# A change to a kernel

A Trainium2 kernel in Tile. Each change is traced through the code before it is run; then its result is given, and at the end why.

## The inputs

From the reference program:

~~~python
kernel_name = 'mk_sandwich_d2_jaxref_r8_b8f403'
~~~

The reference program's inputs, by name, type and shape:

~~~text
L0_attn_x: float32 [4, 1024, 128]
L0_attn_W_in: float32 [512, 128]
L0_attn_conv_w: float32 [256, 1, 3]
L0_attn_conv_b: float32 [256]
L0_attn_W_xproj: float32 [40, 256]
L0_attn_W_dt: float32 [256, 8]
L0_attn_b_dt: float32 [256]
L0_attn_A_log: float32 [256, 16]
L0_attn_D: float32 [256]
L0_attn_W_out: float32 [128, 256]
L0_ffn_gate_w: float32 [8, 128]
L0_ffn_W1: float32 [8, 128, 512]
L0_ffn_b1: float32 [8, 512]
L0_ffn_W2: float32 [8, 512, 128]
L0_ffn_b2: float32 [8, 128]
L0_ffn_sW1: float32 [128, 512]
L0_ffn_sb1: float32 [512]
L0_ffn_sW2: float32 [512, 128]
L0_ffn_sb2: float32 [128]
L1_attn_Wq: float32 [128, 512]
L1_attn_Wkv: float32 [128, 1024]
L1_attn_Wout: float32 [512, 128]
L1_attn_lambda_q1: float32 [32]
L1_attn_lambda_k1: float32 [32]
L1_attn_lambda_q2: float32 [32]
L1_attn_lambda_k2: float32 [32]
L1_attn_gamma: float32 [64]
L1_ffn_ln1_w: float32 [128]
L1_ffn_ln1_b: float32 [128]
L1_ffn_ln2_w: float32 [128]
L1_ffn_ln2_b: float32 [128]
L1_ffn_smha_sim: float32 [128, 8]
L1_ffn_smha_gates: float32 [8]
L1_ffn_q_proj: float32 [8, 128, 128]
L1_ffn_k_proj: float32 [8, 128, 128]
L1_ffn_v_proj: float32 [8, 128, 128]
L1_ffn_o_proj: float32 [8, 128, 128]
L1_ffn_moe_sim: float32 [128, 8]
L1_ffn_moe_gates: float32 [8]
L1_ffn_w1: float32 [8, 128, 128]
L1_ffn_w2: float32 [8, 128, 128]
~~~

## The kernel

This version passes the check below.

~~~python
import math
from contextlib import ExitStack
import concourse.bass as bass
import concourse.tile as tile
from concourse import mybir
from concourse._compat import with_exitstack
from concourse.masks import make_causal_mask, make_identity
F32 = mybir.dt.float32
AF = mybir.ActivationFunctionType
ALU = mybir.AluOpType
AX = mybir.AxisListType
PSUM = bass.MemoryType.PSUM
DRAM = bass.MemoryType.DRAM
P = 128
B, T, C = 4, 1024, 128
NB = T // P
HALF = 512
LN_EPS = 1e-5
NS, DTR, DE = 16, 8, 256
NPROJ = DTR + 2 * NS
E, FF = 8, 512
NK = FF // P
H, HD = 8, 32
LAMBDA_INIT = 0.8 - 0.6 * math.exp(-0.3 * 1)
RMS_EPS = 1e-8
V_CW, V_CB, V_BDT, V_D, V_A = 0, 3, 4, 5, 6
NV = V_A + NS
def bc(ap, shape):
    return ap.unsqueeze(len(shape) - 1).to_broadcast(shape)
@with_exitstack
def model_kernel(ctx: ExitStack, tc: tile.TileContext, a: dict, out: bass.AP, phases: int = 4):
    nc = tc.nc
    const = ctx.enter_context(tc.tile_pool(name="const", bufs=1))
    small = ctx.enter_context(tc.tile_pool(name="small", bufs=3))
    x_d = a["x"].rearrange("b (n p) c -> b p n c", p=P)
    out_d = out.rearrange("b (n p) c -> b p n c", p=P)
    xs = [const.tile([P, NB, C], F32, name=f"x{b}") for b in range(B)]
    nc.sync.dma_start(xs[0], x_d[0])
    wa = tc.alloc_tile_pool(name="wa", bufs=1, side="right")
    def load(pool, name, shape, src, eng):
        t = pool.tile(shape, F32, name=name)
        eng.dma_start(t, src)
        return t
    vec = load(wa, "vec", [P, 2, NV], a["vec"].rearrange("(h p) v -> p h v", p=P), nc.scalar)
    w_in = load(wa, "w_in", [P, 2 * DE * 1], a["w_in"][:, 0 : 2 * DE], nc.scalar)
    w_x = load(wa, "w_x", [P, 2, NPROJ], a["w_x"].rearrange("(h p) r -> p h r", p=P), nc.scalar)
    w_dt = load(wa, "w_dt", [DTR, DE], a["w_dt"], nc.scalar)
    w_o = load(wa, "w_o", [P, 2, C], a["w_o"].rearrange("(h p) c -> p h c", p=P), nc.scalar)
    for b in range(1, B):
        nc.sync.dma_start(xs[b], x_d[b])
    gate_w = load(wa, "gate_w", [P, E], a["gate_w"], nc.sync)
    b1 = load(wa, "b1", [P, (E + 1) * NK], a["b1"], nc.sync)
    b2 = load(wa, "b2", [E + 1, C], a["b2"], nc.sync)
    w1 = wa.tile([P, E + 1, FF], F32, name="w1")
    w2 = wa.tile([P, E + 1, NK, C], F32, name="w2")
    nc.sync.dma_start(w1[:, 0:E, :], a["w1"].rearrange("e c f -> c e f"))
    nc.sync.dma_start(w1[:, E, :], a["sw1"])
    nc.sync.dma_start(w2[:, 0:E, :, :], a["w2"].rearrange("e (k p) c -> p e k c", p=P))
    nc.sync.dma_start(w2[:, E, :, :], a["sw2"].rearrange("(k p) c -> p k c", p=P))
    ident = const.tile([P, P], F32, name="ident")
    make_identity(nc, ident)
    eps = const.tile([P, 1], F32, name="eps")
    nc.vector.memset(eps, LN_EPS)
    before = const.tile([P, E, E], F32, name="before")
    nc.vector.memset(before, 0.0)
    for e in range(1, E):
        nc.vector.memset(before[:, e, 0:e], 1.0)
    sel = const.tile([E + 1, E, P], F32, name="sel")
    nc.vector.tensor_copy(sel, bc(ident[0 : E + 1, 0:E], [E + 1, E, P]))
    def ln_stats(src, n):
        st = small.tile([P, NB, 6], F32, name="ln_st")
        mv = small.tile([P, NB, 2], F32, name="ln_mv")
        for i in range(n):
            nc.vector.bn_stats(st[:, i, :], src[:, i, :])
            nc.vector.bn_aggr(mv[:, i, :], st[:, i, :])
        sd = small.tile([P, NB], F32, name="ln_sd")
        nc.scalar.activation(sd[:, 0:n], mv[:, 0:n, 1], AF.Sqrt, bias=eps)
        rs = small.tile([P, NB], F32, name="ln_rs")
        nc.vector.reciprocal(rs[:, 0:n], sd[:, 0:n])
        return mv, rs
    def layernorm(dst, src, n):
        mv, rs = ln_stats(src, n)
        for i in range(n):
            nc.vector.tensor_scalar(
                dst[:, i, :], src[:, i, :], mv[:, i, 0:1], rs[:, i : i + 1], ALU.subtract, ALU.mult
            )
    def add_layernorm(dst, src, n, pool):
        y = pool.tile([P, n, C], F32, name="ln_y")
        layernorm(y, src, n)
        nc.vector.tensor_tensor(dst, dst, y, ALU.add)
    def transpose_blocks(dst, src, n, pool, tag):
        for g in range(0, n, 4):
            ps = pool.tile([P, HALF], F32, name="tr_ps", tag=tag)
            m = min(4, n - g)
            for i in range(m):
                nc.tensor.transpose(ps[:, i * P : (i + 1) * P], src[:, g + i, :], ident)
            nc.scalar.copy(dst[:, g * P : (g + m) * P], ps[:, 0 : m * P])
    def top2(dst, v, n, pool):
        shape = [P, n, E, E]
        other = v.unsqueeze(2).to_broadcast(shape)
        own = v.unsqueeze(3).to_broadcast(shape)
        gt = pool.tile(shape, F32, name="t2_gt")
        eq = pool.tile(shape, F32, name="t2_eq")
        nc.vector.tensor_tensor(gt, other, own, ALU.is_gt)
        nc.vector.tensor_tensor(eq, other, own, ALU.is_equal)
        nc.vector.tensor_tensor(eq, eq, before.unsqueeze(1).to_broadcast(shape), ALU.mult)
        nc.vector.tensor_tensor(gt, gt, eq, ALU.add)
        rank = pool.tile([P, n, E], F32, name="t2_rank")
        nc.vector.tensor_reduce(rank, gt, AX.X, ALU.add)
        nc.vector.tensor_single_scalar(dst, rank, 2.0, ALU.is_lt)
    def normalized(dst, w, n, pool):
        s = pool.tile([P, n], F32, name="nm_s")
        nc.vector.tensor_reduce(s, w, AX.X, ALU.add)
        r = pool.tile([P, n], F32, name="nm_r")
        nc.vector.reciprocal(r, s)
        nc.vector.tensor_tensor(dst, w, bc(r, [P, n, E]), ALU.mult)
    with ExitStack() as ph:
        p1 = ph.enter_context(tc.tile_pool(name="m1", bufs=1))
        p2 = ph.enter_context(tc.tile_pool(name="m2", bufs=2))
        ps = ph.enter_context(tc.tile_pool(name="m_ps", bufs=4, space=PSUM))
        ps_y = ph.enter_context(tc.tile_pool(name="m_psy", bufs=1, space=PSUM))
        dr = ph.enter_context(tc.tile_pool(name="m_dram", bufs=2, space=DRAM))
        neg_a = wa.tile([P, 2, NS], F32, name="neg_a")
        nc.scalar.activation(neg_a, vec[:, :, V_A : V_A + NS], AF.Exp)
        nc.vector.tensor_scalar_mul(neg_a, neg_a, -1.0)
        for b in range(B):
            xn = p1.tile([P, NB, C], F32, name="m_xn")
            layernorm(xn, xs[b], NB)
            xnT = p1.tile([P, T], F32, name="m_xnT")
            transpose_blocks(xnT, xn, NB, ps, "mps")
            u = p1.tile([P, 2, T + 2], F32, name="m_u")
            nc.gpsimd.memset(u[:, :, 0:1], 0.0)
            nc.gpsimd.memset(u[:, :, T + 1 : T + 2], 0.0)
            zs = p2.tile([P, 2, T], F32, name="m_zs")
            for j in range(4):
                for h in range(2):
                    cols = slice(h * HALF, (h + 1) * HALF)
                    pp = ps.tile([P, HALF], F32, name="m_pp", tag="mps")
                    nc.tensor.matmul(pp, w_in[:, j * P : (j + 1) * P], xnT[:, cols], start=True, stop=True)
                    if j < 2:
                        nc.vector.tensor_copy(u[:, j, 1 + h * HALF : 1 + (h + 1) * HALF], pp)
                    else:
                        nc.scalar.activation(zs[:, j - 2, cols], pp, AF.Silu)
            uc = p2.tile([P, 2, T], F32, name="m_uc")
            for j in range(2):
                cv = p2.tile([P, T], F32, name="m_cv", tag="m_tmp")
                nc.vector.tensor_scalar_mul(cv, u[:, j, 0:T], vec[:, j, V_CW : V_CW + 1])
                for k in range(1, 3):
                    nc.vector.scalar_tensor_tensor(
                        cv, u[:, j, k : k + T], vec[:, j, V_CW + k : V_CW + k + 1], cv, ALU.mult, ALU.add
                    )
                nc.scalar.activation(uc[:, j, :], cv, AF.Silu, bias=vec[:, j, V_CB : V_CB + 1])
            proj = p1.tile([NPROJ, T], F32, name="m_proj")
            for h in range(2):
                cols = slice(h * HALF, (h + 1) * HALF)
                pp = ps.tile([P, HALF], F32, name="m_pp", tag="mps")
                for j in range(2):
                    nc.tensor.matmul(pp[0:NPROJ, :], w_x[:, j, :], uc[:, j, cols], start=j == 0, stop=j == 1)
                nc.scalar.copy(proj[:, cols], pp[0:NPROJ, :])
            bc_d = dr.tile([NPROJ, T], F32, name="m_bcd")
            nc.sync.dma_start(bc_d, proj)
            delta = p2.tile([P, 2, T], F32, name="m_delta")
            du = p2.tile([P, 2, T], F32, name="m_du")
            for j in range(2):
                ex = p2.tile([P, T], F32, name="m_ex", tag="m_tmp")
                lg = p2.tile([P, T], F32, name="m_lg", tag="m_lg", bufs=1)
                bdt = vec[:, j, V_BDT : V_BDT + 1]
                for h in range(2):
                    cols = slice(h * HALF, (h + 1) * HALF)
                    pp = ps.tile([P, HALF], F32, name="m_pp", tag="mps")
                    nc.tensor.matmul(pp, w_dt[:, j * P : (j + 1) * P], proj[0:DTR, cols], start=True, stop=True)
                    nc.scalar.activation(ex[:, cols], pp, AF.Abs, bias=bdt)
                    nc.vector.tensor_scalar(delta[:, j, cols], pp, bdt, 0.0, ALU.add, ALU.max)
                nc.scalar.activation(ex, ex, AF.Exp, scale=-1.0)
                nc.scalar.activation(lg, ex, AF.Ln, bias=1.0)
                nc.vector.tensor_tensor(delta[:, j, :], delta[:, j, :], lg, ALU.add)
                nc.vector.tensor_scalar(lg, ex, 1.0, -1.0, ALU.add, ALU.add)
                nc.vector.tensor_tensor(ex, ex, lg, ALU.subtract)
                nc.vector.tensor_tensor(delta[:, j, :], delta[:, j, :], ex, ALU.add)
                nc.vector.tensor_tensor(du[:, j, :], delta[:, j, :], uc[:, j, :], ALU.mult)
            y_ps = [ps_y.tile([P, T], F32, name=f"m_y{j}") for j in range(2)]
            for n in range(NS):
                bt = p2.tile([P, T], F32, name="m_bt")
                nc.sync.dma_start(bt, bc_d[DTR + n, :].partition_broadcast(P))
                ct = p2.tile([P, T], F32, name="m_ct")
                nc.sync.dma_start(ct, bc_d[DTR + NS + n, :].partition_broadcast(P))
                for j in range(2):
                    da = p2.tile([P, T], F32, name="m_da")
                    nc.scalar.activation(da, delta[:, j, :], AF.Exp, scale=neg_a[:, j, n : n + 1])
                    hb = p2.tile([P, T], F32, name="m_hb")
                    nc.vector.tensor_tensor(hb, du[:, j, :], bt, ALU.mult)
                    hh = p2.tile([P, T], F32, name="m_hh")
                    nc.vector.tensor_tensor_scan(hh, da, hb, 0.0, ALU.mult, ALU.add)
                    nc.vector.tensor_tensor(hb, hh, ct, ALU.mult)
                    for h in range(2):
                        cols = slice(h * HALF, (h + 1) * HALF)
                        nc.tensor.matmul(y_ps[j][:, cols], ident, hb[:, cols], start=n == 0, stop=n == NS - 1)
            y = uc
            for j in range(2):
                nc.vector.scalar_tensor_tensor(
                    y[:, j, :], uc[:, j, :], vec[:, j, V_D : V_D + 1], y_ps[j], ALU.mult, ALU.add
                )
                nc.vector.tensor_tensor(y[:, j, :], y[:, j, :], zs[:, j, :], ALU.mult)
            for g in range(2):
                po = ps.tile([P, 4, C], F32, name="m_po", tag="mps")
                for i in range(4):
                    t0 = (g * 4 + i) * P
                    for j in range(2):
                        nc.tensor.matmul(po[:, i, :], y[:, j, t0 : t0 + P], w_o[:, j, :], start=j == 0, stop=j == 1)
                add_layernorm(xs[b][:, g * 4 : g * 4 + 4, :], po, 4, small)
    wb = ctx.enter_context(tc.tile_pool(name="wb", bufs=1, reuse_waits="tile"))
    w_q = load(wb, "w_q", [P, 2 * H * HD], a["w_q"], nc.sync)
    w_kv = load(wb, "w_kv", [P, 4 * H * HD], a["w_kv"], nc.sync)
    w_out = load(wb, "w_out", [P, 4, C], a["w_out"].rearrange("(k p) c -> p k c", p=P), nc.sync)
    lams = load(wb, "lams", [P, 4, HD], a["lams"].partition_broadcast(P).rearrange("p (k d) -> p k d", k=4), nc.sync)
    gam = load(wb, "gam", [P, 1], a["gam"].unsqueeze(1), nc.sync)
    lnw = load(wb, "lnw", [P, 4, C], a["lnw"].partition_broadcast(P).rearrange("p (k d) -> p k d", k=4), nc.sync)
    sims = load(wb, "sims", [P, 2 * E], a["sims"], nc.sync)
    gates = load(wb, "gates", [P, 2 * E], a["gates"].partition_broadcast(P), nc.sync)
    ew = {}
    for nm in ("q_proj", "k_proj", "v_proj", "o_proj", "e_w1", "e_w2"):
        ew[nm] = load(wb, nm, [P, E, P], a[nm].rearrange("e c h -> c e h"), nc.sync)
    def expert_bcast(combT, e, cols, pool, tag):
        k = combT.shape[0]
        bp = pool.tile([P, HALF], F32, name="eb_ps", tag=tag)
        nc.tensor.matmul(bp, sel[0:k, e, :], combT[:, cols], start=True, stop=True)
        return bp
    def comb_transpose(dst, src, k, pool, tag):
        for g in range(2):
            tp = pool.tile([P, HALF], F32, name="ct_ps", tag=tag)
            for i in range(4):
                nc.tensor.transpose(tp[0:k, i * P : (i + 1) * P], src[:, g * 4 + i, :], ident)
            nc.scalar.copy(dst[:, g * HALF : (g + 1) * HALF], tp[0:k, :])
    with ExitStack() as ph:
        p1 = ph.enter_context(tc.tile_pool(name="f1", bufs=1))
        p2 = ph.enter_context(tc.tile_pool(name="f2", bufs=2))
        p3 = ph.enter_context(tc.tile_pool(name="f3", bufs=3))
        ps_h = ph.enter_context(tc.tile_pool(name="f_psh", bufs=3, space=PSUM))
        ps_b = ph.enter_context(tc.tile_pool(name="f_psb", bufs=2, space=PSUM))
        ps_y = ph.enter_context(tc.tile_pool(name="f_psy", bufs=2, space=PSUM))
        ps_t = ph.enter_context(tc.tile_pool(name="f_pst", bufs=1, space=PSUM))
        for b in range(B if phases > 1 else 0):
            xn = p2.tile([P, NB, C], F32, name="f_xn")
            layernorm(xn, xs[b], NB)
            xnT = p2.tile([P, T], F32, name="f_xnT")
            transpose_blocks(xnT, xn, NB, ps_t, "fpt")
            lg = ps_t.tile([P, NB, E], F32, name="f_lg", tag="fpt")
            for i in range(NB):
                nc.tensor.matmul(lg[:, i, :], xnT[:, i * P : (i + 1) * P], gate_w, start=True, stop=True)
            mx = p1.tile([P, NB], F32, name="f_mx")
            nc.vector.tensor_reduce(mx, lg, AX.X, ALU.max)
            pr = p1.tile([P, NB, E], F32, name="f_pr")
            nc.vector.tensor_tensor(pr, lg, bc(mx, [P, NB, E]), ALU.subtract)
            nc.scalar.activation(pr, pr, AF.Exp)
            s2 = p1.tile([P, NB, E], F32, name="f_s2")
            top2(s2, pr, NB, p1)
            nc.vector.tensor_tensor(pr, pr, s2, ALU.mult)
            comb = p1.tile([P, NB, E + 1], F32, name="f_comb")
            nc.vector.memset(comb[:, :, E : E + 1], 1.0)
            normalized(comb[:, :, 0:E], pr, NB, p1)
            combT = p2.tile([E + 1, T], F32, name="f_combT")
            comb_transpose(combT, comb, E + 1, ps_t, "fpt")
            for h in range(2):
                cols = slice(h * HALF, (h + 1) * HALF)
                yp = ps_y.tile([P, HALF], F32, name="f_yp")
                nc.tensor.matmul(yp, b2, combT[:, cols], start=True, stop=False)
                def up(e):
                    ht = p3.tile([P, NK, HALF], F32, name="f_ht")
                    for k in range(NK):
                        hp = ps_h.tile([P, HALF], F32, name="f_hp")
                        nc.tensor.matmul(hp, w1[:, e, k * P : (k + 1) * P], xnT[:, cols], start=True, stop=True)
                        i = e * NK + k
                        nc.scalar.activation(ht[:, k, :], hp, AF.Gelu, bias=b1[:, i : i + 1])
                    if e < E:
                        bp = expert_bcast(combT, e, cols, ps_b, "fpb")
                        nc.vector.tensor_tensor(ht, ht, bp.unsqueeze(1).to_broadcast([P, NK, HALF]), ALU.mult)
                    return ht
                ht = up(0)
                for e in range(E + 1):
                    nxt = up(e + 1) if e < E else None
                    for k in range(NK):
                        nc.tensor.matmul(
                            yp, w2[:, e, k, :], ht[:, k, :], start=False, stop=e == E and k == NK - 1
                        )
                    ht = nxt
                yT = p2.tile([P, 4, P], F32, name="f_yT")
                nc.vector.tensor_copy(yT.rearrange("p a c -> p (a c)"), yp)
                tp = ps_t.tile([P, 4, C], F32, name="f_tp", tag="fpt")
                for i in range(4):
                    nc.tensor.transpose(tp[:, i, :], yT[:, i, :], ident)
                add_layernorm(xs[b][:, h * 4 : h * 4 + 4, :], tp, 4, small)
    wa.release()
    with ExitStack() as ph:
        p1 = ph.enter_context(tc.tile_pool(name="d1", bufs=1))
        p2 = ph.enter_context(tc.tile_pool(name="d2", bufs=2))
        ps_s = ph.enter_context(tc.tile_pool(name="d_pss", bufs=3, space=PSUM))
        ps_t = ph.enter_context(tc.tile_pool(name="d_pst", bufs=1, space=PSUM))
        ps_v = ph.enter_context(tc.tile_pool(name="d_psv", bufs=1, space=PSUM))
        lm = p1.tile([P, 2, HD], F32, name="d_lm")
        nc.vector.tensor_tensor(lm, lams[:, 0:4:2, :], lams[:, 1:4:2, :], ALU.mult)
        le = p1.tile([P, 2], F32, name="d_le")
        nc.vector.tensor_reduce(le, lm, AX.X, ALU.add)
        nc.scalar.activation(le, le, AF.Exp)
        nlam = p1.tile([P, 1], F32, name="d_nlam")
        nc.vector.tensor_tensor(nlam, le[:, 1:2], le[:, 0:1], ALU.subtract)
        nc.vector.tensor_scalar_add(nlam, nlam, -LAMBDA_INIT)
        rows = p1.tile([P, 4], F32, name="d_rows")
        nc.vector.memset(rows, 0.0)
        for r in range(4):
            nc.vector.memset(rows[r * HD : (r + 1) * HD, r : r + 1], 1.0)
        for k in range(4):
            nc.vector.tensor_scalar(w_out[:, k, :], w_out[:, k, :], gam, 1.0 - LAMBDA_INIT, ALU.mult, ALU.mult)
        for b in range(B if phases > 2 else 0):
            xn = p1.tile([P, NB, C], F32, name="d_xn")
            layernorm(xn, xs[b], NB)
            xnT = p1.tile([P, T], F32, name="d_xnT")
            transpose_blocks(xnT, xn, NB, ps_v, "dpv")
            qT = p1.tile([P, 4, T], F32, name="d_qT")
            kT = p1.tile([P, 4, T], F32, name="d_kT")
            for j in range(4):
                for h in range(2):
                    cols = slice(h * HALF, (h + 1) * HALF)
                    for dst, w, sc in ((qT, w_q, HD**-0.5), (kT, w_kv, 1.0)):
                        pp = ps_v.tile([P, HALF], F32, name="d_pp", tag="dpv")
                        nc.tensor.matmul(pp, w[:, j * P : (j + 1) * P], xnT[:, cols], start=True, stop=True)
                        nc.vector.tensor_scalar_mul(dst[:, j, cols], pp, sc)
            v = p1.tile([P, NB, 2 * H * HD], F32, name="d_v")
            for i in range(NB):
                pp = ps_v.tile([P, HALF], F32, name="d_pp", tag="dpv")
                nc.tensor.matmul(pp, xnT[:, i * P : (i + 1) * P], w_kv[:, 2 * H * HD :], start=True, stop=True)
                nc.scalar.copy(v[:, i, :], pp)
            oT = p1.tile([P, 4, T], F32, name="d_oT")
            r12 = p1.tile([P, NB, H, 2], F32, name="d_r12")
            def head_queries(h):
                qz = []
                for s in range(2):
                    j, r = (2 * h + s) // 4, (2 * h + s) % 4
                    t = p2.tile([P, T], F32, name="d_qz", bufs=4)
                    nc.scalar.mul(t, qT[:, j, :], rows[:, r : r + 1])
                    qz.append(t)
                return qz
            def scores(h, qb, qz):
                pe, se = [], small.tile([P, 2], F32, name="d_se", bufs=6)
                for s in range(2):
                    sp = ps_s.tile([P, T], F32, name="d_sp")
                    for c in range(2):
                        cols = slice(c * HALF, (c + 1) * HALF)
                        nc.tensor.matmul(
                            sp[:, cols],
                            qz[s][:, qb * P : (qb + 1) * P],
                            kT[:, h // 2, cols],
                            start=True,
                            stop=True,
                        )
                    m = small.tile([P, 1], F32, name="d_m", bufs=6)
                    nc.vector.tensor_reduce(m, sp, AX.X, ALU.max, negate=True)
                    pt = p2.tile([P, T], F32, name=f"d_pt{s}", tag=f"d_pt{s}", bufs=3 - s)
                    nc.scalar.activation(pt, sp, AF.Exp, bias=m, accum_out=se[:, s : s + 1])
                    pe.append(pt)
                rr = r12[:, qb, h, :]
                nc.vector.reciprocal(rr, se)
                cf = small.tile([P, 1], F32, name="d_cf", bufs=6)
                nc.vector.tensor_scalar(cf, rr[:, 1:2], se[:, 0:1], nlam, ALU.mult, ALU.mult)
                nc.vector.scalar_tensor_tensor(pe[0], pe[1], cf, pe[0], ALU.mult, ALU.add)
                return pe[0]
            def values(h, qb, pw, wT):
                qi = qb % 4
                for c in range(2):
                    tp = ps_t.tile([P, 4, P], F32, name="d_tp")
                    for i in range(4):
                        kb = c * 4 + i
                        nc.tensor.transpose(tp[:, i, :], pw[:, kb * P : (kb + 1) * P], ident)
                    nc.scalar.copy(wT[:, c * 4 : c * 4 + 4, qi * P : (qi + 1) * P], tp)
                if qi < 3:
                    return
                o0 = h % 2 * 64
                op = ps_v.tile([P, HALF], F32, name="d_op", tag="dpv")
                for kb in range(NB):
                    nc.tensor.matmul(
                        op[o0 : o0 + 64, :],
                        v[:, kb, h * 64 : (h + 1) * 64],
                        wT[:, kb, :],
                        start=kb == 0,
                        stop=kb == NB - 1,
                    )
                q0 = (qb - 3) * P
                nc.vector.tensor_copy(oT[o0 : o0 + 64, h // 2, q0 : q0 + HALF], op[o0 : o0 + 64, :])
            wait, wT = None, None
            for h in range(H):
                qz = head_queries(h)
                for qb in range(NB):
                    pw = scores(h, qb, qz)
                    if wait is not None:
                        values(*wait)
                    if qb % 4 == 0:
                        wT = p2.tile([P, NB, HALF], F32, name="d_wT")
                    wait = (h, qb, pw, wT)
            values(*wait)
            at = qT.rearrange("p j t -> p (j t)").rearrange("p (n h d) -> p n h d", h=H, d=2 * HD)
            ss = p1.tile([P, NB, H], F32, name="d_ss")
            for i in range(NB):
                tp = ps_v.tile([P, H, 2 * HD], F32, name="d_tp2", tag="dpv")
                for j in range(4):
                    nc.tensor.transpose(tp[:, 2 * j : 2 * j + 2, :].rearrange("p a c -> p (a c)"), oT[:, j, i * P : (i + 1) * P], ident)
                nc.vector.tensor_tensor(at[:, i, :, :], tp, bc(r12[:, i, :, 0], [P, H, 2 * HD]), ALU.mult)
                sq = p2.tile([P, H, 2 * HD], F32, name="d_sq", tag="d_pt1")
                nc.scalar.activation(sq, at[:, i, :, :], AF.Square)
                nc.vector.tensor_reduce(ss[:, i, :], sq, AX.X, ALU.add)
            nc.scalar.activation(ss, ss, AF.Sqrt, scale=1.0 / (2 * HD))
            nc.vector.tensor_scalar_add(ss, ss, RMS_EPS)
            rn = p1.tile([P, NB, H], F32, name="d_rn")
            nc.vector.reciprocal(rn, ss)
            aT = oT
            for i in range(NB):
                nc.vector.tensor_tensor(at[:, i, :, :], at[:, i, :, :], bc(rn[:, i, :], [P, H, 2 * HD]), ALU.mult)
                tp = ps_v.tile([P, 4, P], F32, name="d_tp3", tag="dpv")
                for j in range(4):
                    nc.tensor.transpose(tp[:, j, :], at[:, i, 2 * j : 2 * j + 2, :].rearrange("p a c -> p (a c)"), ident)
                nc.scalar.copy(aT[:, :, i * P : (i + 1) * P], tp)
            for g in range(2):
                po = ps_v.tile([P, 4, C], F32, name="d_po", tag="dpv")
                for i in range(4):
                    t0 = (g * 4 + i) * P
                    for j in range(4):
                        nc.tensor.matmul(po[:, i, :], aT[:, j, t0 : t0 + P], w_out[:, j, :], start=j == 0, stop=j == 3)
                add_layernorm(xs[b][:, g * 4 : g * 4 + 4, :], po, 4, small)
    with ExitStack() as ph:
        p1 = ph.enter_context(tc.tile_pool(name="r1", bufs=1))
        p2 = ph.enter_context(tc.tile_pool(name="r2", bufs=2))
        ps = ph.enter_context(tc.tile_pool(name="r_ps", bufs=4, space=PSUM))
        ps_2 = ph.enter_context(tc.tile_pool(name="r_ps2", bufs=2, space=PSUM))
        causal = p1.tile([P, P], F32, name="causal")
        make_causal_mask(nc, causal, mask_val=-3.0e38)
        ones = p1.tile([P, P], F32, name="ones")
        nc.vector.memset(ones, 1.0)
        sq = p1.tile([P, 2 * E], F32, name="r_sq")
        nc.vector.tensor_tensor(sq, sims, sims, ALU.mult)
        cs = ps.tile([P, 2 * E], F32, name="r_cs", tag="rps")
        nc.tensor.matmul(cs, ones, sq, start=True, stop=True)
        nc.scalar.activation(sq, cs, AF.Sqrt)
        nc.vector.tensor_scalar_max(sq, sq, 1e-12)
        rq = p1.tile([P, 2 * E], F32, name="r_rq")
        nc.vector.reciprocal(rq, sq)
        simn = p1.tile([P, 2 * E], F32, name="r_simn")
        nc.vector.tensor_tensor(simn, sims, rq, ALU.mult)
        nc.scalar.activation(gates, gates, AF.Sigmoid)
        def affine(t, k):
            for o, op in ((0, ALU.mult), (1, ALU.add)):
                w = lnw[:, k + o, :].unsqueeze(1).to_broadcast([P, NB, C])
                nc.vector.tensor_tensor(t, t, w, op)
        def gating(rw, nT, n, k):
            sq = p2.tile([P, NB, C], F32, name="g_sq", tag="r_big")
            nc.scalar.activation(sq, n, AF.Square)
            nn = p1.tile([P, NB], F32, name="g_nn")
            nc.vector.tensor_reduce(nn, sq, AX.X, ALU.add)
            nc.scalar.activation(nn, nn, AF.Sqrt)
            nc.vector.tensor_scalar_max(nn, nn, 1e-12)
            rn = p1.tile([P, NB], F32, name="g_rn")
            nc.vector.reciprocal(rn, nn)
            lp = ps.tile([P, NB, E], F32, name="g_lp", tag="rps")
            for i in range(NB):
                nc.tensor.matmul(lp[:, i, :], nT[:, i * P : (i + 1) * P], simn[:, k * E : (k + 1) * E], start=True, stop=True)
            l = p1.tile([P, NB, E], F32, name="g_l")
            nc.vector.tensor_tensor(l, lp, bc(rn, [P, NB, E]), ALU.mult)
            nc.vector.tensor_tensor(l, l, gates[:, k * E : (k + 1) * E].unsqueeze(1).to_broadcast([P, NB, E]), ALU.subtract)
            on = p1.tile([P, NB, E], F32, name="g_on")
            nc.vector.tensor_single_scalar(on, l, 0.0, ALU.is_gt)
            no = p1.tile([P, NB], F32, name="g_no")
            nc.vector.tensor_reduce(no, on, AX.X, ALU.max)
            nc.vector.tensor_single_scalar(no, no, 0.0, ALU.is_equal)
            t2 = p1.tile([P, NB, E], F32, name="g_t2")
            top2(t2, l, NB, p1)
            nc.vector.tensor_tensor(t2, t2, bc(no, [P, NB, E]), ALU.mult)
            nc.vector.tensor_tensor(on, on, t2, ALU.max)
            nc.vector.tensor_scalar_max(l, l, 0.0)
            nc.scalar.activation(l, l, AF.Exp)
            nc.vector.tensor_tensor(l, l, on, ALU.mult)
            normalized(rw, l, NB, p1)
        SC = P**-0.5
        for b in range(B if phases > 3 else 0):
            xin = p1.tile([P, NB, C], F32, name="r_xin", bufs=2)
            layernorm(xin, xs[b], NB)
            n1 = p1.tile([P, NB, C], F32, name="r_n", bufs=2)
            layernorm(n1, xin, NB)
            affine(n1, 0)
            nT = p1.tile([P, T], F32, name="r_nT", bufs=2)
            transpose_blocks(nT, n1, NB, ps, "rps")
            rw = p1.tile([P, NB, E], F32, name="r_rw", bufs=2)
            gating(rw, nT, n1, 0)
            def scaled_T(dst, src, i):
                sc = p2.tile([P, E, C], F32, name="r_sc", tag="r_big")
                nc.vector.tensor_tensor(
                    sc, src.unsqueeze(1).to_broadcast([P, E, C]), bc(rw[:, i, :], [P, E, C]), ALU.mult
                )
                tp = ps_2.tile([P, E, P], F32, name="r_tp", tag="rps2")
                for e in range(E):
                    nc.tensor.transpose(tp[:, e, :], sc[:, e, :], ident)
                nc.scalar.copy(dst, tp)
            nsT = p1.tile([P, E, T], F32, name="r_nsT")
            for i in range(NB):
                scaled_T(nsT[:, :, i * P : (i + 1) * P], n1[:, i, :], i)
            qkv = {}
            for nm in ("q_proj", "k_proj", "v_proj"):
                t = p1.tile([P, T], F32, name=f"r_{nm}")
                for h in range(2):
                    cols = slice(h * HALF, (h + 1) * HALF)
                    pp = ps.tile([P, HALF], F32, name="r_pp", tag="rps")
                    for e in range(E):
                        nc.tensor.matmul(pp, ew[nm][:, e, :], nsT[:, e, cols], start=e == 0, stop=e == E - 1)
                    nc.vector.tensor_copy(t[:, cols], pp)
                qkv[nm] = t
            q, k = qkv["q_proj"], qkv["k_proj"]
            v = p1.tile([P, NB * P], F32, name="r_v", bufs=2)
            transpose_blocks(v, qkv["v_proj"].rearrange("p (n c) -> p n c", c=P), NB, ps, "rps")
            hs = p1.tile([P, NB, C], F32, name="r_hs", bufs=2)
            for qb in range(NB):
                nk = (qb + 1) * P
                sp = ps_2.tile([P, T], F32, name="r_sp", tag="rps2")
                for c in range(0, nk, HALF):
                    cols = slice(c, min(c + HALF, nk))
                    nc.tensor.matmul(sp[:, cols], q[:, qb * P : nk], k[:, cols], start=True, stop=True)
                nc.vector.tensor_tensor(sp[:, qb * P : nk], sp[:, qb * P : nk], causal, ALU.add)
                m = small.tile([P, 1], F32, name="r_m")
                nc.vector.tensor_reduce(m, sp[:, 0:nk], AX.X, ALU.max)
                nc.vector.tensor_scalar_mul(m, m, -SC)
                pt = p2.tile([P, T], F32, name="r_pt")
                se = small.tile([P, 1], F32, name="r_se")
                nc.scalar.activation(pt[:, 0:nk], sp[:, 0:nk], AF.Exp, bias=m, scale=SC, accum_out=se)
                ri = small.tile([P, 1], F32, name="r_ri")
                nc.vector.reciprocal(ri, se)
                tp = ps_2.tile([P, T], F32, name="r_tp", tag="rps2")
                for kb in range(qb + 1):
                    nc.tensor.transpose(tp[:, kb * P : (kb + 1) * P], pt[:, kb * P : (kb + 1) * P], ident)
                pT = p2.tile([P, T], F32, name="r_pT")
                nc.scalar.copy(pT[:, 0:nk], tp[:, 0:nk])
                op = ps.tile([P, P], F32, name="r_op", tag="rps")
                for kb in range(qb + 1):
                    kc = slice(kb * P, (kb + 1) * P)
                    nc.tensor.matmul(op, pT[:, kc], v[:, kc], start=kb == 0, stop=kb == qb)
                at = p2.tile([P, P], F32, name="r_at")
                nc.vector.tensor_scalar_mul(at, op, ri)
                asT = p2.tile([P, E, P], F32, name="r_asT")
                scaled_T(asT, at, qb)
                po = ps.tile([P, C], F32, name="r_po", tag="rps")
                for e in range(E):
                    nc.tensor.matmul(po, asT[:, e, :], ew["o_proj"][:, e, :], start=e == 0, stop=e == E - 1)
                nc.vector.tensor_tensor(hs[:, qb, :], po, xin[:, qb, :], ALU.add)
            n2 = p1.tile([P, NB, C], F32, name="r_n", bufs=2)
            layernorm(n2, hs, NB)
            affine(n2, 2)
            nT = p1.tile([P, T], F32, name="r_nT", bufs=2)
            transpose_blocks(nT, n2, NB, ps, "rps")
            rw2 = p1.tile([P, NB, E], F32, name="r_rw2", bufs=2)
            gating(rw2, nT, n2, 1)
            rT = p1.tile([E, T], F32, name="r_rT", bufs=2)
            comb_transpose(rT, rw2, E, ps, "rps")
            for h in range(2):
                cols = slice(h * HALF, (h + 1) * HALF)
                yp = ps_2.tile([P, HALF], F32, name="r_yp", tag="rps2")
                def up(e):
                    ip = ps.tile([P, HALF], F32, name="r_ip", tag="rps")
                    nc.tensor.matmul(ip, ew["e_w1"][:, e, :], nT[:, cols], start=True, stop=True)
                    it = p2.tile([P, HALF], F32, name="r_it", bufs=3)
                    nc.scalar.activation(it, ip, AF.Gelu)
                    bp = expert_bcast(rT, e, cols, ps, "rps")
                    nc.vector.tensor_tensor(it, it, bp, ALU.mult)
                    return it
                it = up(0)
                for e in range(E):
                    nxt = up(e + 1) if e < E - 1 else None
                    nc.tensor.matmul(yp, ew["e_w2"][:, e, :], it, start=e == 0, stop=e == E - 1)
                    it = nxt
                yT = p2.tile([P, 4, P], F32, name="r_yT")
                nc.vector.tensor_copy(yT.rearrange("p a c -> p (a c)"), yp)
                tp = ps.tile([P, 4, C], F32, name="r_tp2", tag="rps")
                for i in range(4):
                    nc.tensor.transpose(tp[:, i, :], yT[:, i, :], ident)
                blk = slice(h * 4, h * 4 + 4)
                nc.vector.tensor_tensor(hs[:, blk, :], hs[:, blk, :], tp, ALU.add)
                add_layernorm(xs[b][:, blk, :], hs[:, blk, :], 4, small)
                nc.sync.dma_start(out_d[b, :, blk, :], xs[b][:, blk, :])
        if phases < 4:
            for b in range(B):
                nc.sync.dma_start(out_d[b], xs[b])
def kernel(**inputs):
    import numpy as np
    import concourse.bacc as bacc
    from concourse.bass_utils import run_bass_kernel_spmd as run
    def L0(n):
        return np.asarray(inputs["L0_" + n])
    def L1(n):
        return np.asarray(inputs["L1_" + n])
    w_x = L0("attn_W_xproj")
    nb = 2 * NS
    arrays = {
        "x": L0("attn_x"),
        "w_in": L0("attn_W_in").T,
        "vec": np.concatenate(
            [
                L0("attn_conv_w")[:, 0, :],
                L0("attn_conv_b")[:, None],
                L0("attn_b_dt")[:, None],
                L0("attn_D")[:, None],
                L0("attn_A_log"),
            ],
            axis=1,
        ),
        "w_x": np.concatenate([w_x[nb:], w_x[:nb]], axis=0).T,
        "w_dt": L0("attn_W_dt").T,
        "w_o": L0("attn_W_out").T,
        "gate_w": L0("ffn_gate_w").T,
        "w1": L0("ffn_W1"),
        "sw1": L0("ffn_sW1"),
        "b1": np.concatenate([L0("ffn_b1"), L0("ffn_sb1")[None]], axis=0).reshape(-1, P).T,
        "w2": L0("ffn_W2"),
        "sw2": L0("ffn_sW2"),
        "b2": np.concatenate([L0("ffn_b2"), L0("ffn_sb2")[None]], axis=0),
        "w_q": L1("attn_Wq"),
        "w_kv": L1("attn_Wkv"),
        "w_out": L1("attn_Wout"),
        "lams": np.concatenate([L1("attn_lambda_" + n) for n in ("q1", "k1", "q2", "k2")]),
        "gam": np.concatenate([L1("attn_gamma")] * 2),
        "lnw": np.concatenate([L1("ffn_" + n) for n in ("ln1_w", "ln1_b", "ln2_w", "ln2_b")]),
        "sims": np.concatenate([L1("ffn_smha_sim"), L1("ffn_moe_sim")], axis=1),
        "gates": np.concatenate([L1("ffn_smha_gates"), L1("ffn_moe_gates")]),
        "q_proj": L1("ffn_q_proj"),
        "k_proj": L1("ffn_k_proj"),
        "v_proj": L1("ffn_v_proj"),
        "o_proj": L1("ffn_o_proj"),
        "e_w1": L1("ffn_w1"),
        "e_w2": L1("ffn_w2"),
    }
    arrays = {n: np.ascontiguousarray(v) for n, v in arrays.items()}
    nc = bacc.Bacc("TRN2", target_bir_lowering=False, num_devices=1)
    args = {
        n: nc.dram_tensor(f"in_{n}_dram", v.shape, mybir.dt.from_np(v.dtype), kind="ExternalInput").ap()
        for n, v in arrays.items()
    }
    res = nc.dram_tensor("out_dram", (B, T, C), F32, kind="ExternalOutput").ap()
    with tile.TileContext(nc) as tc:
        model_kernel(tc, args, res)
    r = run(nc, [{f"in_{n}_dram": v for n, v in arrays.items()}], core_ids=[0])
    return r.results[0]["out_dram"]
~~~

## The check

Each version is built for the chip and then run in the instruction-level simulator with its race detector on. The run must end, and the outputs must be finite and agree with the reference within bounds. A version can fail by a data race, a semaphore race, a deadlock, NaN or inf, wrong values, a read of memory that it has not written, or a refusal by the build. The simulator fills memory that was never written with NaN and refuses most reads of bytes that still belong to an earlier tile. Tile gives a tile its slot at its first write; tiles of one tag take their slots in the order in which the code first writes them, while other ready work may be reordered; a deadlock over slots is found when the kernel is built. The race detector takes semaphore waits and drains, with what follows from them, as order. Queue order serves between TensorE's matmuls and transposes, except in the row-tile case below; on another engine it does not order a compute instruction's write after an earlier compute instruction's read, whatever the distance. It also counts as data races, when nothing orders them, two engines on one PSUM bank and 32-partition quadrant, reads included; two matmuls from different row tiles of one tiling mode into one bank and quadrant; and two Pool instructions in which different Q7 cores both read or both write the same 16 partitions, the cores being counted from each operand's start partition. A wait on an engine's compute instruction covers its earlier compute instructions. Most reads of SBUF or PSUM bytes last written under another tensor's name are refused, padding included.

## Change 1, to the kernel above

~~~diff
--- before.py
+++ after.py
@@ -477,7 +477,7 @@
             nc.vector.tensor_tensor(l, l, on, ALU.mult)
             normalized(rw, l, NB, p1)
         SC = P**-0.5
-        for b in range(B if phases > 3 else 0):
+        def batch(b):
             xin = p1.tile([P, NB, C], F32, name="r_xin", bufs=2)
             layernorm(xin, xs[b], NB)
             n1 = p1.tile([P, NB, C], F32, name="r_n", bufs=2)
@@ -487,6 +487,7 @@
             transpose_blocks(nT, n1, NB, ps, "rps")
             rw = p1.tile([P, NB, E], F32, name="r_rw", bufs=2)
             gating(rw, nT, n1, 0)
+            yield
             def scaled_T(dst, src, i):
                 sc = p2.tile([P, E, C], F32, name="r_sc", tag="r_big")
                 nc.vector.tensor_tensor(
@@ -499,9 +500,11 @@
             nsT = p1.tile([P, E, T], F32, name="r_nsT")
             for i in range(NB):
                 scaled_T(nsT[:, :, i * P : (i + 1) * P], n1[:, i, :], i)
+                if i % 4 == 3:
+                    yield
             qkv = {}
             for nm in ("q_proj", "k_proj", "v_proj"):
-                t = p1.tile([P, T], F32, name=f"r_{nm}")
+                t = p1.tile([P, T], F32, name=f"r_{nm}", bufs=1 if nm == "v_proj" else 2)
                 for h in range(2):
                     cols = slice(h * HALF, (h + 1) * HALF)
                     pp = ps.tile([P, HALF], F32, name="r_pp", tag="rps")
@@ -509,10 +512,11 @@
                         nc.tensor.matmul(pp, ew[nm][:, e, :], nsT[:, e, cols], start=e == 0, stop=e == E - 1)
                     nc.vector.tensor_copy(t[:, cols], pp)
                 qkv[nm] = t
+                yield
             q, k = qkv["q_proj"], qkv["k_proj"]
             v = p1.tile([P, NB * P], F32, name="r_v", bufs=2)
             transpose_blocks(v, qkv["v_proj"].rearrange("p (n c) -> p n c", c=P), NB, ps, "rps")
-            hs = p1.tile([P, NB, C], F32, name="r_hs", bufs=2)
+            hs = xin
             for qb in range(NB):
                 nk = (qb + 1) * P
                 sp = ps_2.tile([P, T], F32, name="r_sp", tag="rps2")
@@ -545,6 +549,7 @@
                 for e in range(E):
                     nc.tensor.matmul(po, asT[:, e, :], ew["o_proj"][:, e, :], start=e == 0, stop=e == E - 1)
                 nc.vector.tensor_tensor(hs[:, qb, :], po, xin[:, qb, :], ALU.add)
+                yield
             n2 = p1.tile([P, NB, C], F32, name="r_n", bufs=2)
             layernorm(n2, hs, NB)
             affine(n2, 2)
@@ -554,6 +559,7 @@
             gating(rw2, nT, n2, 1)
             rT = p1.tile([E, T], F32, name="r_rT", bufs=2)
             comb_transpose(rT, rw2, E, ps, "rps")
+            yield
             for h in range(2):
                 cols = slice(h * HALF, (h + 1) * HALF)
                 yp = ps_2.tile([P, HALF], F32, name="r_yp", tag="rps2")
@@ -570,6 +576,8 @@
                     nxt = up(e + 1) if e < E - 1 else None
                     nc.tensor.matmul(yp, ew["e_w2"][:, e, :], it, start=e == 0, stop=e == E - 1)
                     it = nxt
+                    if e % 4 == 3:
+                        yield
                 yT = p2.tile([P, 4, P], F32, name="r_yT")
                 nc.vector.tensor_copy(yT.rearrange("p a c -> p (a c)"), yp)
                 tp = ps.tile([P, 4, C], F32, name="r_tp2", tag="rps")
@@ -579,6 +587,17 @@
                 nc.vector.tensor_tensor(hs[:, blk, :], hs[:, blk, :], tp, ALU.add)
                 add_layernorm(xs[b][:, blk, :], hs[:, blk, :], 4, small)
                 nc.sync.dma_start(out_d[b, :, blk, :], xs[b][:, blk, :])
+        AHEAD = 12
+        live, b = [], 0
+        last = B if phases > 3 else 0
+        while live or b < last:
+            if b < last and (not live or len(live) < 2 and live[-1][1] >= AHEAD):
+                live.append([batch(b), 0])
+                b += 1
+            for g in list(live):
+                g[1] += 1
+                if next(g[0], g) is g:
+                    live.remove(g)
         if phases < 4:
             for b in range(B):
                 nc.sync.dma_start(out_d[b], xs[b])
~~~

### Trace

1. Hunks in order.
 - The `for b` loop becomes a generator `batch(b)`. All its tiles (`r_xin`, `r_n`, `r_nT`, `r_rw`) may now be live for two batches.
 - A `yield` follows the first `gating`.
 - A `yield` comes at i = 3 and i = 7 of the `scaled_T` loop (`r_nsT`, `r_big`, `rps2`).
 - `r_q_proj` and `r_k_proj` go from 1 to 2 slots, and `r_v_proj` stays at 1. Each projection ends with a `yield`.
 - `hs = xin` drops tag `r_hs`.
 - A `yield` follows each `qb`, another follows `comb_transpose`, and one comes at e = 3 and e = 7 of each expert half. The last ones fall while `yp` (`rps2`) is open.
 - A driver loop with `AHEAD = 12` and at most two live generators is added.

2. Steps per batch.
 - Step 1 ends after gating. Steps 2 and 3 cover `nsT`, steps 4 to 6 the projections, and steps 7 to 14 qb 0..7.
 - Step 15 covers `n2`, the second gating and `rT`. Steps 16 and 17 are the h=0 experts. Step 18 is the h=0 tail plus the h=1 experts 0..3, and step 19 is h=1 experts 4..7.
 - Step 20 is the tail and the return.
 - `next(g[0], g) is g` is false on a yield (None) and true on exhaustion, so 20 calls finish a batch and remove it.

3. Driver trips.
 - Round 1 appends batch 0, and rounds 1 to 12 run it alone. At the top of round 13 `live[-1][1]` is 12, so batch 1 joins. In round r, batch 0 runs step r and then batch 1 runs step r−12.
 - Batch 0 ends in round 20, when batch 1 is at 8. Batch 1 is alone for steps 9 to 12 in rounds 21 to 24, and batch 2 joins in round 25. The pattern repeats up to batch 3.
 - After that `b < last` is false and the loop drains. With phases = 4, `last` is 4, so all outputs are stored.

4. Python scoping. Could one batch's closure see another's `rw`, `nT` or `cols`? Each generator call has its own frame, and `scaled_T` and `up` are defined inside it. `b` is a parameter, so the driver's `b += 1` does not reach `xs[b]`. Names such as `k`, `v`, `at` and `hs` are assigned in the frame before they are read. `SC`, `p1`, `ps` and `ps_2` come from the enclosing function and keep their phase-r meaning until the last `next`.

5. Space. Removing `r_hs` frees 2 × 4 KiB per partition. The second `r_q_proj` and `r_k_proj` slots add 2 × 4 KiB. The net change is zero. PSUM stays at 4 one-bank slots in `rps` and 2 two-bank slots in `rps2`, 8 banks in all.

6. `hs = xin`. The line is `nc.vector.tensor_tensor(hs[:, qb, :], po, xin[:, qb, :], ALU.add)`. Input and output are now the same access pattern, with the same element at the same place. A two-tensor op cannot use the two-port mode that splits an operand in halves, so the in-place form is sound. One input is PSUM and the other SBUF, within the one-PSUM-input rule. Does anything need the old `xin` later? Only `layernorm(n1, xin, NB)`, traced before, and block qb's own add. `layernorm(n2, hs, NB)` follows all eight adds, so every block holds the residual sum. Values agree with the earlier version.

7. Two-slot tags held across rounds.
 - `r_xin`: b0 is live in rounds 1–20, b1 starts in round 13, and b2 in round 25 takes b0's slot, already finished with.
 - `r_n`: the order is n1(b0), n1(b1) at round 13, n2(b0) at round 15, n1(b2) at round 25, n2(b1) at round 27. n2(b0) takes the slot of n1(b0), whose last read is step 3. By round 25 both n1(b1), last read in round 15, and n2(b0), read last in its gating and transposes, are finished with, so n1(b2) can take one of the two slots and n2(b1) the other.
 - `r_nT`: the same order. nT(b0, second) is read through step 19, and the next tile, at round 25, can use the other slot.
 - `r_rw`: b0 is read by `scaled_T(asT, at, qb)` until step 14, b1 is written in round 13, and b2 comes in round 25. Two slots suffice.
 - `r_q_proj`/`r_k_proj`: b0's last read is step 14 and b1's first write is round 16.
 - `r_v`: b0 ends at step 14 and b1 starts in round 19.

8. One-slot tags. `r_nsT` of b0 ends at step 6, and b1's starts in round 14. `r_v_proj` is written in step 6 and read at the head of step 7, with no other batch writing it between. The `g_*`, `t2_*` and `nm_*` tiles live inside one `gating` call, which contains no yield. None is open across a switch.

9. `rps2` is the tight one. In round 19 `yp` (b0, h=1) is complete but its reader `nc.vector.tensor_copy(yT..., yp)` is written only in round 20. Between them batch 1 step 7 writes `sp`, then `tp`, then `scaled_T`'s `tp`, all under `rps2` with two slots. Can these wait for ever?
 - If a freed slot may be taken in any order, `sp` uses the other slot, and its last reader is the Exp into `pt`. `tp` then takes that slot, and the `scaled_T` tile follows once `pT` is copied. `sp` and `tp` are never needed open together.
 - If slots rotate strictly, `tp` waits for `yp`, hence for the `yT` copy. That copy needs only the finished matmuls and an `r_yT` slot (two), and nothing of batch 1. Being ready work, it may be placed ahead of the blocked transpose.
 - Both readings terminate.

10. Is there a cycle through `rps`? Batch 0's `r_tp2` of h=1 comes after batch 1's qb=0 `op` and `po` in tag order. `po` needs `asT`, hence the `rps2` tiles, hence at worst the `yT` copy. The `yT` copy does not need `r_tp2`. `yT` of h=0 is released by its transposes in step 18, earlier. No edge returns.

11. Expert yields. At e = 3, `it` of e+1 is held, but `r_it` has three slots and the other batch is at steps 4 or 6, so it writes no `r_it`. At e = 7 `nxt` is None. `ip` and `bp` are both consumed before the yield, so no `rps` slot is held.

12. PSUM accumulation. `yp`'s group stays open while batch 1 issues `start=True` matmuls. The Trainium skill says such a start clears bits over its own 2 KiB bank only, and two live tiles never share a bank, so the partial sum survives. Cross-engine same-bank accesses remain within single tiles and are serialised by Tile.

13. `small` tiles (`ln_*`, `r_m`, `r_se`, `r_ri`) are used up inside one step. The last store reads `xs[b]`, written just before it, and the other batch touches another `xs`.

14. Weighing. No race, unwritten read, space growth or changed arithmetic was found. The riskiest new access is the late read of `yp` past three `rps2` tiles of the other batch, closed by `nc.vector.tensor_copy(yT..., yp)` depending on none of them. The forecast is a pass, with slot deadlock as the residual risk.

Verdict before the run: it passes the check (chance of passing: 88 in 100).

### Result

The version passed the check.

## Why change 1 passed

A near version deadlocked:

~~~text
DeadlockException: Deadlock detected!
Tile r_xin_15962 (needed by I-15985, InstTensorScalarPtr from kernel.py::84) is waiting for a slot of tag 'r_xin' (without tag= or offset=, a tile's tag is its name) of pool 'r1' (bufs=2); all of that tag's slots are held by r_xin_14530, r_xin_15006.
If the tiles on a line above must be live at the same time, raise bufs= for their tag or give some of them another tag.
  line 659, in kernel: with tile.TileContext(nc) as tc:
~~~

From that version to this one:

~~~diff
--- before.py
+++ after.py
@@ -588,9 +588,9 @@
                 add_layernorm(xs[b][:, blk, :], hs[:, blk, :], 4, small)
                 nc.sync.dma_start(out_d[b, :, blk, :], xs[b][:, blk, :])
-        AHEAD = 9
+        AHEAD = 12
         live, b = [], 0
         last = B if phases > 3 else 0
         while live or b < last:
-            if b < last and (not live or live[-1][1] >= AHEAD):
+            if b < last and (not live or len(live) < 2 and live[-1][1] >= AHEAD):
                 live.append([batch(b), 0])
                 b += 1
~~~

The easiest break is `hs = xin`. With `r_hs` gone, each batch holds its `r_xin` slot until its last `add_layernorm(xs[b][:, blk, :], hs[:, blk, :], 4, small)`, in its 20th call, and the tag has `bufs=2`.

The driver protects this. With `AHEAD = 12`, batch 1 joins in round 13 and batch 2 in round 25, after batch 0 ended in round 20; `len(live) < 2` also bars a third batch.

The near version had `AHEAD = 9` and no cap. By count, batch 1 joins in round 10 and batch 2 in round 19. There batch 2's `layernorm(xin, xs[b], NB)` is traced before batch 0's 20th call. The message shows a `TensorScalarPtr` needing a third `r_xin`, both slots held, likely by batches 0 and 1.

Reordering could not help. Tiles of one tag are first written in code order, a rule of the check. Batch 0's last `ln_st` and `r_tp2` therefore come after batch 2's `ln_st` for `layernorm(n1, xin, NB)` and its first `rps` tiles, which need the missing `xin`. The link through those tags comes from the code; the message names only `r_xin`.

By count either altered line alone keeps a third batch out; neither was run alone.

On a chip. No chip run of this version is shown, and a pass in the simulator leaves that open.

The trace in hindsight. The forecast was right. Steps 2, 3 and 7 decided it: 20 calls per batch, joins in rounds 13 and 25, and two slots enough for `r_xin`, with batch 2 taking batch 0's finished slot. Recounted, these hold. The result settles the doubt of steps 9 and 10 over slot deadlock through `rps2` and `rps` for this build. Step 9 left open which way slots are chosen and argued both cases; the pass does not tell which one Tile uses.

To carry over. When a loop becomes interleaved generators and a tile's life is stretched to the batch's end, count by rounds how many batches hold that tag when the next one first writes it, and whether the releasing work stands behind that write in tag order.
